# A change to a kernel

A Trainium2 kernel in Tile for eight cores. Each change is traced through the code before it is run; then its result is given, and at the end why.

## The inputs

From the reference program:

~~~python
kernel_name = 'mk_adaln_d1_jaxref_r8_09cd5b'
_drawn_inputs = setup_float32
def setup_float32(seed: int=0):
    np.random.seed(seed)
    _w = jnp.asarray
    def _L0_attn_setup():
        import jax, jax.numpy as jnp
        import numpy as np
        D = 128
        key = jax.random.key(0)
        ks = jax.random.split(key, 7)
        s = 1.0 / np.sqrt(D)
        return {'x': jax.random.normal(ks[0], (4, 256, D), dtype=jnp.float32), 'Wq': jax.random.uniform(ks[1], (D, D), jnp.float32, -s, s), 'bq': jax.random.uniform(ks[2], (D,), jnp.float32, -s, s), 'Wk': jax.random.uniform(ks[3], (D, D), jnp.float32, -s, s), 'bk': jax.random.uniform(ks[4], (D,), jnp.float32, -s, s), 'Wv': jax.random.uniform(ks[5], (D, D), jnp.float32, -s, s), 'bv': jax.random.uniform(ks[6], (D,), jnp.float32, -s, s)}
    _L0_attn_in = _L0_attn_setup()
    def _L0_ffn_setup():
        import jax, jax.numpy as jnp
        import numpy as np
        EMBED_DIM = 128
        HIDDEN_DIM = 512
        NUM_EXPERTS = 8
        TOP_K = 2
        key = jax.random.key(0)
        ks = jax.random.split(key, 4)
        std1 = float(np.sqrt(2.0 / EMBED_DIM))
        std2 = float(np.sqrt(2.0 / HIDDEN_DIM))
        x = jax.random.normal(ks[0], (1, 256, EMBED_DIM), dtype=jnp.float32)
        w_router = jax.random.normal(ks[1], (EMBED_DIM, NUM_EXPERTS), dtype=jnp.float32) * 0.02
        w1 = jax.random.normal(ks[2], (NUM_EXPERTS, EMBED_DIM, HIDDEN_DIM), dtype=jnp.float32) * std1
        b1 = jnp.zeros((NUM_EXPERTS, HIDDEN_DIM), dtype=jnp.float32)
        w2 = jax.random.normal(ks[3], (NUM_EXPERTS, HIDDEN_DIM, EMBED_DIM), dtype=jnp.float32) * std2
        b2 = jnp.zeros((NUM_EXPERTS, EMBED_DIM), dtype=jnp.float32)
        return {'x': x, 'w_router': w_router, 'w1': w1, 'b1': b1, 'w2': w2, 'b2': b2}
    _L0_ffn_in = _L0_ffn_setup()
    _L0_c = _w((lambda *s: np.random.randn(*s).astype(np.float32) * 0.05)(4, 128))
    _L0_wmod = _w((lambda *s: np.random.randn(*s).astype(np.float32) * 0.05)(128, 6 * 128) * 128 ** (-0.5))
    _d = {'L0_attn_x': _L0_attn_in['x'], 'L0_attn_Wq': _L0_attn_in['Wq'], 'L0_attn_bq': _L0_attn_in['bq'], 'L0_attn_Wk': _L0_attn_in['Wk'], 'L0_attn_bk': _L0_attn_in['bk'], 'L0_attn_Wv': _L0_attn_in['Wv'], 'L0_attn_bv': _L0_attn_in['bv'], 'L0_ffn_w_router': _L0_ffn_in['w_router'], 'L0_ffn_w1': _L0_ffn_in['w1'], 'L0_ffn_b1': _L0_ffn_in['b1'], 'L0_ffn_w2': _L0_ffn_in['w2'], 'L0_ffn_b2': _L0_ffn_in['b2'], 'L0_c': _L0_c, 'L0_wmod': _L0_wmod}
    _x0 = _d['L0_attn_x']
    _d['L0_attn_x'] = jax.random.normal(jax.random.fold_in(jax.random.key(0), 1), (4, 1024, 128), dtype=_x0.dtype)
    del _x0
    return _d
def setup_float32(seed=0):
    import zlib
    import numpy as np
    out = dict(_drawn_inputs(seed))
    spreads = {'L0_ffn_b1': (0.0, 0.8), 'L0_ffn_b2': (0.0, 0.8)}
    factors = {'L0_attn_bq': 3.924, 'L0_attn_bk': 8.0, 'L0_attn_bv': 3.66}
    for name, (base, spread) in spreads.items():
        noise = np.random.default_rng([zlib.crc32(name.encode()), seed]).standard_normal(out[name].shape)
        drawn = base * np.exp(spread * noise) if base else spread * noise
        out[name] = jnp.asarray(drawn.astype(out[name].dtype))
    for name, factor in factors.items():
        out[name] = (out[name] * factor).astype(out[name].dtype)
    return out
def setup_inputs():
    return {k: jnp.asarray(v).astype(jnp.bfloat16) for k, v in setup_float32(0).items()}
~~~

## The kernel

This version passes the check below.

~~~python
from contextlib import ExitStack
import concourse.bass as bass
from concourse import mybir
from concourse.libnrt import (
    PhysicalAddress,
    get_dma_mask_from_physical,
    logical_to_physical_core_id,
)
ACT = mybir.ActivationFunctionType
ALU = mybir.AluOpType
AX = mybir.AxisListType
BF16 = mybir.dt.bfloat16
F32 = mybir.dt.float32
U32 = mybir.dt.uint32
P = 128
D = 128
E = 8
H = 512
NC = 8
T = 4
ARMS = 256
PIECES = ((0, 2), (2, 2))
NT = 2 * T
def input_shard_spec():
    batch = ("core_a", "core_b")
    return {
        "L0_attn_x": (batch, None, None),
        "L0_c": (batch, None),
    }
def _send_plan(arm):
    rank = arm.logical % NC
    node = arm.node_id_4
    base = arm.logical - rank
    phys = [logical_to_physical_core_id(base + r, node, trn_type="TRN2") for r in range(NC)]
    masks = [get_dma_mask_from_physical(phys[r], phys[0]) for r in range(NC)]
    return rank, PhysicalAddress.from_phys(phys[0], node_id=node), masks
def kernel(tc, ins, outs):
    nc = tc.nc
    out = outs[0]
    x = ins["L0_attn_x"]
    ET = mybir.EngineType
    with ExitStack() as ctx:
        const = ctx.enter_context(tc.sbuf_pool(name="const", bufs=1))
        work = ctx.enter_context(tc.sbuf_pool(name="work", bufs=2))
        gpool = ctx.enter_context(tc.sbuf_pool(name="gpool", bufs=3))
        psT = ctx.enter_context(tc.psum_pool(name="psT", bufs=2))
        psM = ctx.enter_context(tc.psum_pool(name="psM", bufs=2))
        def big():
            return psS.tile([P, 1024], F32, name="big", tag="big")
        def stt(dtype=F32):
            return psT.tile([P, 512], dtype, name="stt", tag="stt")
        def mid(dtype=F32):
            return psM.tile([P, 512], dtype, name="mid", tag="mid")
        front = ExitStack()
        attn = ExitStack()
        ps1 = front.enter_context(tc.psum_pool(name="ps1", bufs=1))
        ps_t = [ps1.tile([P, 512], BF16, name=f"ps_t{g}", tag=f"t{g}") for g in range(3)]
        ps_x = mid()
        ps_g = ps1.tile([P, 512], F32, name="ps_g")
        every = [const.tile([P, NC, n * D], BF16, name=f"every{t0}") for t0, n in PIECES]
        for ev in every:
            nc.vector.memset(ev[:].bitcast(U32), 0)
        with tc.manual_schedule():
            junk = const.tile([P, 512], BF16, name="junk")
            nc.gpsimd.memset(junk[:], 0.5)
            ident = const.tile([P, P], BF16, name="ident")
            nc.gpsimd.memset(ident[:], 1.0)
            nc.gpsimd.affine_select(
                out=ident[:], in_=ident[:], compare_op=ALU.is_equal, fill=0.0, base=0,
                pattern=[[-1, P]], channel_multiplier=1,
            )
            epst = const.tile([P, 1], F32, name="epst")
            nc.gpsimd.memset(epst[:], 1e-5)
            one4 = const.tile([P, 4], F32, name="one4")
            nc.gpsimd.memset(one4[:, 0:4:2], 0.0)
            nc.gpsimd.memset(one4[:, 1:4:2], 1.0)
            ones = const.tile([P, P], BF16, name="ones")
            nc.gpsimd.memset(ones[:], 1.0)
            eidx = const.tile([P, E], F32, name="eidx")
            nc.gpsimd.iota(eidx[:], pattern=[[1, E]], base=0, channel_multiplier=0,
                           allow_small_or_imprecise_dtypes=True)
            mhalf = const.tile([P, 2], F32, name="mhalf")
            nc.gpsimd.memset(mhalf[:], -0.5)
            vt = const.tile([P, NT, D + 1], BF16, name="vt")
            nc.gpsimd.memset(vt[:, :, D : D + 1], 1.0)
        cc = ctx.enter_context(
            tc.collective(replica_groups=[list(range(NC))], shared_outs=[ev[:] for ev in every], sems=2)
        )
        recv = cc.sems
        with tc.manual_schedule():
            nc.scalar.preload_act_table_set("natural_log_exp_and_others")
            xs = const.tile([P, 2, T, D], BF16, name="xs")
            x_v = x.rearrange("b (h p j) d -> (b p) h j d", h=2, p=P, j=T)
            nc.sync.dma_start(out=xs[:, 0], in_=x_v[:, 0])
            nc.scalar.dma_start(out=xs[:, 1], in_=x_v[:, 1])
            ccol = const.tile([P, 1], BF16, name="ccol")
            nc.sync.dma_start(out=ccol[:], in_=ins["L0_c"].rearrange("b d -> d b"))
            wmod = const.tile([P, 6, D], BF16, name="wmod")
            nc.scalar.dma_start(out=wmod[:], in_=ins["L0_wmod"].rearrange("k (s d) -> k s d", s=6))
            wq = const.tile([P, D], BF16, name="wq")
            nc.sync.dma_start(out=wq[:], in_=ins["L0_attn_Wq"][:, :])
            wk = const.tile([P, D], BF16, name="wk")
            nc.scalar.dma_start(out=wk[:], in_=ins["L0_attn_Wk"][:, :])
            wv = const.tile([P, D], BF16, name="wv")
            nc.sync.dma_start(out=wv[:], in_=ins["L0_attn_Wv"][:, :])
            bq = const.tile([P, 1], BF16, name="bq")
            nc.sync.dma_start(out=bq[:], in_=ins["L0_attn_bq"].rearrange("(d o) -> d o", o=1))
            bvb = const.tile([P, D], BF16, name="bvb")
            nc.sync.dma_start(
                out=bvb[:], in_=ins["L0_attn_bv"].rearrange("(o d) -> o d", o=1).broadcast_to([P, D])
            )
            rank_sp = nc.sync.partition_id()
            half = rank_sp % 2
            half_pe = nc.tensor.partition_id() % 2
            xo = const.tile([P, T, D], BF16, name="xo")
            nc.sync.dma_start(
                out=xo[:],
                in_=x[:, bass.ds(half * (T * P), T * P), :].rearrange("b (p j) d -> (b p) j d", p=P),
            )
            w1 = const.tile([P, E, P, 4], BF16, name="w1")
            w2 = const.tile([P, E, 4, D], BF16, name="w2")
            wr = const.tile([P, E], BF16, name="wr")
            b1 = const.tile([P, E, 4], BF16, name="b1")
            b2 = const.tile([E, D], BF16, name="b2")
            for g in range(0, E, 2):
                nc.sync.dma_start(
                    out=w2[:, g : g + 2],
                    in_=ins["L0_ffn_w2"][g : g + 2].rearrange("e (p c) d -> p e c d", p=P),
                )
                if g == 0:
                    nc.sync.dma_start(out=b2[:], in_=ins["L0_ffn_b2"][:, :])
                    nc.sync.dma_start(out=wr[:], in_=ins["L0_ffn_w_router"][:, :])
                    nc.sync.dma_start(out=b1[:], in_=ins["L0_ffn_b1"].rearrange("e (p c) -> p e c", p=P))
                nc.sync.dma_start(
                    out=w1[:, g : g + 2],
                    in_=ins["L0_ffn_w1"][g : g + 2].rearrange("e d (p c) -> d e p c", p=P),
                )
            ce = const.tile([P, 1], F32, name="ce")
            nc.scalar.activation(out=ce[:], in_=ccol[:], func=ACT.Exp, scale=-1.0)
            xt = xs[:].rearrange("p h j d -> p (h j) d")
            st = const.tile([P, NT, 6], F32, name="st")
            mean = const.tile([P, NT], F32, name="mean")
            var = const.tile([P, NT], F32, name="var")
            dif = const.tile([P, NT], F32, name="dif")
            rstd = const.tile([P, NT], F32, name="rstd")
            lnv = const.tile([P, NT], F32, name="lnv")
            sc = const.tile([P, P], BF16, name="sc")
            def bn(t):
                nc.vector.bn_stats(out=st[:, t], in_=xt[:, t])
            def agg0(g):
                s = slice(g * 4, g * 4 + 4)
                nc.vector.tensor_tensor(out=dif[:, s], in0=st[:, s, 1], in1=st[:, s, 4], op=ALU.subtract)
                nc.vector.tensor_tensor(out=mean[:, s], in0=st[:, s, 1], in1=st[:, s, 4], op=ALU.add)
                nc.vector.tensor_tensor(out=var[:, s], in0=st[:, s, 2], in1=st[:, s, 5], op=ALU.add)
            def agg1(g):
                s = slice(g * 4, g * 4 + 4)
                nc.vector.scalar_tensor_tensor(
                    out=dif[:, s], in0=dif[:, s], scalar=32.0, in1=dif[:, s], op0=ALU.mult, op1=ALU.mult
                )
                nc.vector.tensor_scalar(
                    out=mean[:, s], in0=mean[:, s], scalar1=0.5, scalar2=None, op0=ALU.mult
                )
            def agg2(g):
                s = slice(g * 4, g * 4 + 4)
                nc.vector.tensor_tensor(out=var[:, s], in0=var[:, s], in1=dif[:, s], op=ALU.add)
                nc.scalar.activation(out=lnv[:, s], in_=var[:, s], func=ACT.Ln, scale=1.0 / D, bias=epst[:])
                nc.scalar.activation(out=rstd[:, s], in_=lnv[:, s], func=ACT.Exp, scale=-0.5)
            def warm(k, n=512, dst=None):
                dst = ps_x if dst is None else dst
                for _ in range(k):
                    nc.tensor.matmul(dst[:, 0:n], lhsT=junk[:, 0:P], rhs=junk[:, 0:n], start=True, stop=True)
            warm(6)
            ps_w = mid()
            nc.tensor.matmul(ps_w[:, 0:128], lhsT=wq[:], rhs=wk[:], start=True, stop=True)
            nc.tensor.matmul(ps_w[:, 128:129], lhsT=wk[:], rhs=bq[:], start=True, stop=True)
            mqk = const.tile([P, D], BF16, name="mqk")
            uq = const.tile([P, 1], F32, name="uq")
            ps_v = stt(BF16)
            nc.tensor.transpose(ps_v[:, 0:128], wv[:], ident[:])
            warm(2)
            for t in range(5):
                bn(t)
            agg0(0)
            bn(5)
            agg1(0)
            bn(6)
            agg2(0)
            nc.scalar.copy(out=mqk[:], in_=ps_w[:, 0:128])
            nc.scalar.copy(out=uq[:], in_=ps_w[:, 128:129])
            bn(7)
            nc.vector.tensor_scalar(out=ce[:], in0=ce[:], scalar1=1.0, scalar2=None, op0=ALU.add)
            agg0(1)
            nc.vector.reciprocal(out=ce[:], in_=ce[:])
            agg1(1)
            nc.vector.tensor_scalar(
                out=sc[:], in0=ccol[:].to_broadcast([P, P]), scalar1=ce[:], scalar2=None, op0=ALU.mult
            )
            agg2(1)
            ps_m = stt()
            for i, s in enumerate((0, 1, 3, 4)):
                nc.tensor.matmul(ps_m[:, i : i + 1], lhsT=wmod[:, s], rhs=sc[:, 0:1], start=True, stop=True)
            for i, s in enumerate((2, 5)):
                nc.tensor.matmul(ps_g[:, i * D : i * D + D], lhsT=sc[:], rhs=wmod[:, s], start=True, stop=True)
            modc = const.tile([P, 4], F32, name="modc")
            gsg = const.tile([P, 2, D], F32, name="gsg")
            gab = const.tile([P, 2, D], F32, name="gab")
            gate = const.tile([P, 2, D], F32, name="gate")
            def gate_op(i, step):
                raw = ps_g[:, i * D : i * D + D]
                if step == 0:
                    nc.vector.tensor_scalar(
                        out=gsg[:, i], in0=raw, scalar1=0.0, scalar2=-0.5, op0=ALU.is_ge, op1=ALU.add
                    )
                elif step == 1:
                    nc.vector.scalar_tensor_tensor(
                        out=gab[:, i], in0=raw, scalar=4.0, in1=gsg[:, i], op0=ALU.mult, op1=ALU.mult
                    )
                else:
                    nc.vector.scalar_tensor_tensor(
                        out=gate[:, i], in0=gab[:, i], scalar=0.5, in1=gsg[:, i], op0=ALU.max, op1=ALU.mult
                    )
            xn = const.tile([P, NT, D], BF16, name="xn")
            hT = const.tile([P, NT, P], BF16, name="hT")
            groups = ((0, 4), (4, 2), (6, 2))
            def xn_tile(t):
                nc.vector.tensor_scalar(
                    out=xn[:, t], in0=xt[:, t], scalar1=mean[:, t : t + 1], scalar2=rstd[:, t : t + 1],
                    op0=ALU.subtract, op1=ALU.mult,
                )
                g = 0 if t < 4 else (t - 4) // 2 + 1
                i = t - groups[g][0]
                nc.tensor.transpose(ps_t[g][:, i * P : (i + 1) * P], xn[:, t], ident[:])
            def modulate(g):
                t0, n = groups[g]
                dst = hT[:, t0 : t0 + n]
                src = ps_t[g][:, 0 : n * P].rearrange("p (j t) -> p j t", j=n)
                if g < 2:
                    nc.scalar.activation(
                        out=dst, in_=src, func=ACT.Identity, scale=modc[:, 1:2], bias=modc[:, 0:1]
                    )
                else:
                    nc.vector.tensor_scalar(
                        out=dst, in0=src, scalar1=modc[:, 1:2], scalar2=modc[:, 0:1], op0=ALU.mult, op1=ALU.add
                    )
            for t in range(8):
                xn_tile(t)
                if t == 1:
                    nc.vector.tensor_tensor(out=modc[:], in0=ps_m[:, 0:4], in1=one4[:], op=ALU.add)
                if t == 3:
                    modulate(0)
                if t == 5:
                    modulate(1)
                warm(1, 128)
            gate_op(0, 0)
            modulate(2)
            gate_op(0, 1)
            warm(2)
            gate_op(0, 2)
            xb = const.tile([P, T, D], F32, name="xb")
            gbv = const.tile([P, D], F32, name="gbv")
            nc.gpsimd.tensor_tensor(out=gbv[:], in0=bvb[:], in1=gate[:, 0], op=ALU.mult)
            for t in range(T):
                nc.gpsimd.tensor_tensor(out=xb[:, t], in0=xo[:, t], in1=gbv[:], op=ALU.add)
            hTf = hT[:].rearrange("p t q -> p (t q)")
            ps_q0, ps_q1 = mid(), mid()
            nc.tensor.matmul(ps_q0[:, 0:P], lhsT=mqk[:], rhs=hTf[:, bass.ds(half_pe * (T * P), P)],
                             start=True, stop=True)
            nc.tensor.matmul(ps_q1[:, 0 : 3 * P], lhsT=mqk[:], rhs=hTf[:, bass.ds(half_pe * (T * P) + P, 3 * P)],
                             start=True, stop=True)
            qT = const.tile([P, T * P], BF16, name="qT")
            nc.vector.tensor_scalar(
                out=qT[:, 0:P], in0=ps_q0[:, 0:P], scalar1=uq[:], scalar2=None, op0=ALU.add
            )
            wvT = const.tile([P, D], BF16, name="wvT")
            nc.vector.tensor_tensor(out=wvT[:], in0=ps_v[:, 0:128], in1=gate[:, 0], op=ALU.mult)
            nc.scalar.activation(out=qT[:, P:512], in_=ps_q1[:, 0 : 3 * P], func=ACT.Identity, bias=uq[:])
            for i in range(3):
                gate_op(1, i)
            gbb = const.tile([P, D], BF16, name="gbb")
            nc.gpsimd.tensor_copy(out=gbb[:], in_=gate[:, 1])
            b2g = const.tile([E, D], BF16, name="b2g")
            nc.gpsimd.tensor_tensor(out=b2g[:], in0=b2[:], in1=gbb[0:E, :], op=ALU.mult)
            w2g = const.tile([P, E, 4, D], BF16, name="w2g")
            def gate_w2(e):
                for c in range(4):
                    nc.gpsimd.tensor_tensor(out=w2g[:, e, c], in0=w2[:, e, c], in1=gbb[:], op=ALU.mult)
            for e in range(5):
                gate_w2(e)
            x1 = const.tile([P, T, D], F32, name="x1")
            h2T = const.tile([P, T, P], BF16, name="h2T")
            dgs, pTs, pso = {}, {}, {}
            s2 = const.tile([P, T, 6], F32, name="s2")
            mv = const.tile([P, T, 2], F32, name="mv")
            ve = const.tile([P, T], F32, name="ve")
            r2 = const.tile([P, T], F32, name="r2")
            rs = const.tile([P, T], F32, name="rs")
            nmx = const.tile([P, T], F32, name="nmx")
            def scores(t):
                ps_s = big()
                for g in range(2):
                    nc.tensor.matmul(
                        ps_s[:, g * 512 : (g + 1) * 512], lhsT=qT[:, t * P : (t + 1) * P],
                        rhs=hTf[:, g * 512 : (g + 1) * 512], start=True, stop=True,
                    )
                nc.vector.tensor_reduce(
                    out=nmx[:, t : t + 1], in_=ps_s[:], axis=AX.X, op=ALU.max, negate=True
                )
            def diag(t):
                dgs[t] = work.tile([P, P], BF16, name="dg", tag="dg")
                nc.scalar.activation(out=dgs[t][:], in_=ident[:], func=ACT.Identity, scale=nmx[:, t : t + 1])
            def scores_t(t, between=None):
                pT = work.tile([P, NT, P], BF16, name="pT", tag="pT")
                for g in range(2):
                    ps_st = stt()
                    for k in range(4):
                        o = ps_st[:, k * P : (k + 1) * P]
                        nc.tensor.matmul(o, lhsT=hT[:, g * 4 + k], rhs=qT[:, t * P : (t + 1) * P],
                                         start=True, stop=False)
                        nc.tensor.matmul(o, lhsT=ones[:], rhs=dgs[t][:], start=False, stop=True)
                    nc.scalar.activation(
                        out=pT[:, g * 4 : g * 4 + 4].rearrange("p t q -> p (t q)"), in_=ps_st[:], func=ACT.Exp
                    )
                    if g == 0 and between is not None:
                        diag(between)
                pTs[t] = pT
            def attend(t):
                ps_o = mid()
                for kt in range(NT):
                    nc.tensor.matmul(
                        ps_o[:, 0 : D + 1], lhsT=pTs[t][:, kt], rhs=vt[:, kt], start=(kt == 0), stop=(kt == NT - 1)
                    )
                pso[t] = ps_o
            def ln2(t, steps):
                c = slice(t, t + 1)
                for step in steps:
                    if step == "r":
                        nc.vector.reciprocal(out=rs[:, c], in_=pso[t][:, D : D + 1])
                    elif step == "x":
                        nc.vector.scalar_tensor_tensor(
                            out=x1[:, t], in0=pso[t][:, 0:D], scalar=rs[:, c], in1=xb[:, t],
                            op0=ALU.mult, op1=ALU.add,
                        )
                    elif step == "s":
                        nc.vector.bn_stats(out=s2[:, t], in_=x1[:, t])
                    elif step == "a":
                        nc.vector.bn_aggr(out=mv[:, t], in_=s2[:, t])
                    elif step == "v":
                        nc.vector.tensor_scalar(
                            out=ve[:, c], in0=mv[:, t, 1:2], scalar1=1e-5, scalar2=None, op0=ALU.add
                        )
                        nc.gpsimd.tensor_tensor(out=r2[:, c], in0=ve[:, c], in1=mhalf[:, 0:1], op=ALU.pow)
                    else:
                        xn2 = work.tile([P, D], BF16, name="xn2", tag="xn2")
                        nc.vector.tensor_scalar(
                            out=xn2[:], in0=x1[:, t], scalar1=mv[:, t, 0:1], scalar2=r2[:, c],
                            op0=ALU.subtract, op1=ALU.mult,
                        )
                        if t % 2 == 0:
                            ps_h[t // 2] = stt(BF16)
                        nc.tensor.transpose(
                            ps_h[t // 2][:, (t % 2) * P : (t % 2 + 1) * P], xn2[:], ident[:]
                        )
            ps_h = {}
            def ln2_out(g):
                nc.vector.tensor_scalar(
                    out=h2T[:, 2 * g : 2 * g + 2],
                    in0=ps_h[g][:, 0 : 2 * P].rearrange("p (t q) -> p t q", t=2),
                    scalar1=modc[:, 3:4], scalar2=modc[:, 2:3], op0=ALU.mult, op1=ALU.add,
                )
            front.close()
            psS = attn.enter_context(tc.psum_pool(name="psS", bufs=2, reuse_waits="tile"))
            scores(0)
            scores(1)
            ps_vv = [stt() for _ in range(2)]
            for t in range(NT):
                nc.tensor.matmul(ps_vv[t // 4][:, (t % 4) * P : (t % 4 + 1) * P], lhsT=hT[:, t], rhs=wvT[:],
                                 start=True, stop=True)
            diag(0)
            for g in range(2):
                nc.scalar.copy(
                    out=vt[:, g * 4 : g * 4 + 4, 0:D], in_=ps_vv[g][:].rearrange("p (t d) -> p t d", t=4)
                )
            scores(2)
            scores_t(0, between=1)
            scores(3)
            scores_t(1, between=2)
            attend(0)
            scores_t(2, between=3)
            attend(1)
            ln2(0, "rxsav")
            ln2(1, "rx")
            scores_t(3)
            nc.scalar.preload_act_table_set("gelu_apprx_tanh_and_others")
            ln2(0, "n")
            ln2(1, "sav")
            gate_w2(5)
            attend(2)
            attend(3)
            ln2(2, "rx")
            ln2(1, "n")
            ln2(2, "s")
            ln2_out(0)
            ln2(2, "av")
            ln2(3, "rxsav")
            for e in range(6, 8):
                gate_w2(e)
            mine = [const.tile([P, n, D], BF16, name=f"mine{t0}") for t0, n in PIECES]
            acc = const.tile([P, T, D], F32, name="acc")
            wt = const.tile([P, T, E], F32, name="wt")
            h2f = h2T[:].rearrange("p t q -> p (t q)")
            gts = {}
            def up_part(u, part):
                e, t0, n = u
                if u not in gts:
                    gts[u] = gpool.tile([P, 4, T * P], BF16, name="gt", tag="gt")
                w = n * P
                for i in range(2):
                    c = part * 2 + i
                    ps = psF.tile([P, 512], F32, name="up", tag="up")
                    nc.tensor.matmul(ps[:, 0:w], lhsT=w1[:, e, :, c],
                                     rhs=h2f[:, t0 * P : t0 * P + w], start=True, stop=True)
                    nc.scalar.activation(
                        out=gts[u][:, c, 0:w], in_=ps[:, 0:w], func=ACT.Gelu_apprx_tanh,
                        bias=b1[:, e, c : c + 1],
                    )
            ps2 = {}
            def down(u, ts):
                e, t0, n = u
                if u not in ps2:
                    ps2[u] = mid() if u == units[2] else stt()
                for t in ts:
                    for c in range(4):
                        nc.tensor.matmul(
                            ps2[u][:, t * P : (t + 1) * P], lhsT=gts[u][:, c, t * P : (t + 1) * P],
                            rhs=w2g[:, e, c], start=(c == 0), stop=(c == 3),
                        )
            def combine(u):
                e, t0, n = u
                for t in range(n):
                    tt = t0 + t
                    piece = 0 if tt < PIECES[1][0] else 1
                    nc.vector.scalar_tensor_tensor(
                        out=acc[:, tt] if e < E - 1 else mine[piece][:, tt - PIECES[piece][0]],
                        in0=ps2[u][:, t * P : (t + 1) * P], scalar=wt[:, tt, e : e + 1], in1=x1[:, tt] if e == 0 else acc[:, tt],
                        op0=ALU.mult, op1=ALU.add,
                    )
            units = [(0, 0, 2), (1, 0, 2), (0, 2, 2), (1, 2, 2)] + [(e, 0, 4) for e in range(2, 6)]
            units += [(e, t0, n) for t0, n in PIECES for e in (6, 7)]
            attn.close()
            psF = ctx.enter_context(tc.psum_pool(name="psF", bufs=4, reuse_waits="tile"))
            up_part(units[0], 0)
            up_part(units[0], 1)
            ln2(2, "n")
            warm(3, dst=stt())
            ln2(3, "n")
            ln2_out(1)
            ps_l = mid()
            up_part(units[1], 0)
            for t in range(T):
                nc.tensor.matmul(ps_l[:, t * E : (t + 1) * E], lhsT=h2T[:, t], rhs=wr[:], start=True, stop=True)
            up_part(units[1], 1)
            down(units[0], (0, 1))
            lg = const.tile([P, T, E], F32, name="lg")
            nc.vector.tensor_copy(out=lg[:], in_=ps_l[:, 0 : T * E].rearrange("p (t e) -> p t e", t=T))
            top = const.tile([P, T, E], F32, name="top")
            tix = const.tile([P, T, E], U32, name="tix")
            for t in range(T):
                nc.vector.max(out=top[:, t], in_=lg[:, t])
            ld = const.tile([P, T, E], F32, name="ld")
            nc.vector.tensor_tensor(
                out=ld[:], in0=lg[:], in1=top[:, :, 0:1].to_broadcast([P, T, E]), op=ALU.subtract
            )
            for t in range(T):
                nc.vector.max_index(out=tix[:, t], in_max=top[:, t], in_values=lg[:, t])
            th = const.tile([P, T, E], F32, name="th")
            nc.scalar.activation(out=th[:], in_=ld[:], func=ACT.Tanh, scale=0.5)
            tif = const.tile([P, T, 2], F32, name="tif")
            nc.vector.tensor_copy(out=tif[:], in_=tix[:, :, 0:2])
            den = const.tile([P, T, E], F32, name="den")
            nc.vector.tensor_scalar(out=den[:], in0=th[:], scalar1=-1.0, scalar2=1.0, op0=ALU.mult, op1=ALU.add)
            mk = const.tile([P, 2, T, E], F32, name="mk")
            eb = eidx[:].rearrange("p (o e) -> p o e", o=1).to_broadcast([P, T, E])
            for k in range(2):
                nc.vector.tensor_tensor(
                    out=mk[:, k], in0=eb, in1=tif[:, :, k : k + 1].to_broadcast([P, T, E]), op=ALU.is_equal
                )
            nc.vector.reciprocal(out=den[:], in_=den[:])
            nc.vector.tensor_tensor(out=mk[:, 0], in0=mk[:, 0], in1=mk[:, 1], op=ALU.add)
            pe = const.tile([P, T, E], F32, name="pe")
            nc.vector.scalar_tensor_tensor(out=pe[:], in0=th[:], scalar=1.0, in1=den[:], op0=ALU.add, op1=ALU.mult)
            sm = const.tile([P, T], F32, name="sm")
            nc.vector.tensor_reduce(out=sm[:], in_=pe[:], axis=AX.X, op=ALU.add)
            nc.vector.tensor_tensor(out=pe[:], in0=pe[:], in1=mk[:, 0], op=ALU.mult)
            nc.vector.reciprocal(out=sm[:], in_=sm[:])
            nc.vector.tensor_tensor(
                out=wt[:], in0=pe[:], in1=sm[:].rearrange("p (t o) -> p t o", o=1).to_broadcast([P, T, E]),
                op=ALU.mult,
            )
            wtb = const.tile([P, T, E], BF16, name="wtb")
            nc.vector.tensor_copy(out=wtb[:], in_=wt[:])
            ps_wt, ps_b = None, None
            for i in range(1, len(units)):
                u = units[i]
                ts = tuple(range(u[2]))
                nxt = units[i + 1] if i + 1 < len(units) else None
                if nxt:
                    up_part(nxt, 0)
                down(u, ts[: len(ts) // 2])
                if nxt:
                    up_part(nxt, 1)
                down(u, ts[len(ts) // 2 :])
                if i == 3:
                    for v in units[:4]:
                        combine(v)
                elif i == 4:
                    ps_wt = mid(BF16)
                    for t in range(T):
                        nc.tensor.transpose(ps_wt[0:E, t * P : (t + 1) * P], wtb[:, t], ident[:])
                    wT = const.tile([E, T, P], BF16, name="wT")
                    nc.vector.tensor_copy(out=wT[:], in_=ps_wt[0:E, :].rearrange("p (t q) -> p t q", t=T))
                    combine(u)
                elif i == 5:
                    ps_b = mid()
                    for t in range(T):
                        nc.tensor.matmul(ps_b[:, t * P : (t + 1) * P], lhsT=wT[:, t], rhs=b2g[:],
                                         start=True, stop=True)
                    combine(u)
                    nc.vector.tensor_tensor(
                        out=acc[:], in0=ps_b[:].rearrange("p (t d) -> p t d", t=T), in1=acc[:], op=ALU.add
                    )
                elif i > 5:
                    combine(u)
        out_v = out.rearrange("b (h p j) d -> p (b h) (j d)", h=2, p=P)
        for i, (t0, n) in enumerate(PIECES):
            mine_f = mine[i][:].rearrange("p t d -> p (t d)")
            for arm in tc.SwitchCoreId([mybir.EngineType.Pool], n=ARMS):
                rank, pa, masks = _send_plan(arm)
                if rank == 0:
                    if i == 0:
                        cc.wait_entry_barrier(synchronizes=[ev[:] for ev in every])
                    total = sum(bin(m).count("1") for m in masks[1:])
                    cc.wait_inc(recv[i], total, acquire=[every[i][:]])
                else:
                    cc.remote_dma(
                        every[i][:, rank], mine_f, remote_sem=recv[i],
                        pid=pa.pnc, routing_id=pa.rid, dma_engine_mask=masks[rank],
                    )
            with tc.If(rank_sp == 0):
                nc.sync.dma_start(out=out_v[:, 0, t0 * D : (t0 + n) * D], in_=mine_f)
                nc.sync.dma_start(out=out_v[:, 1:NC, t0 * D : (t0 + n) * D], in_=every[i][:, 1:NC])
~~~

## The check

Each version is built for the chip and then run in the instruction-level simulator with its race detector on. The run must end, and the outputs must be finite and agree with the reference within bounds. A version can fail by a data race, a semaphore race, a deadlock, NaN or inf, wrong values, a read of memory that it has not written, or a refusal by the build. The simulator fills memory that was never written with NaN and refuses most reads of bytes that still belong to an earlier tile. Tile gives a tile its slot at its first write; tiles of one tag take their slots in the order in which the code first writes them, while other ready work may be reordered; a deadlock over slots is found when the kernel is built.

## Change 1, to the kernel above

~~~diff
--- before.py
+++ after.py
@@ -222,11 +222,18 @@
             xn = const.tile([P, NT, D], BF16, name="xn")
             hT = const.tile([P, NT, P], BF16, name="hT")
             groups = ((0, 4), (4, 2), (6, 2))
+            nmr3 = const.tile([P, 1], F32, name="nmr3")
             def xn_tile(t):
-                nc.vector.tensor_scalar(
-                    out=xn[:, t], in0=xt[:, t], scalar1=mean[:, t : t + 1], scalar2=rstd[:, t : t + 1],
-                    op0=ALU.subtract, op1=ALU.mult,
-                )
+                if t == 3:
+                    nc.scalar.activation(
+                        out=xn[:, t], in_=xt[:, t], func=ACT.Identity, scale=rstd[:, t : t + 1], bias=nmr3[:]
+                    )
+                else:
+                    eng = nc.gpsimd if t == 7 else nc.vector
+                    eng.tensor_scalar(
+                        out=xn[:, t], in0=xt[:, t], scalar1=mean[:, t : t + 1], scalar2=rstd[:, t : t + 1],
+                        op0=ALU.subtract, op1=ALU.mult,
+                    )
                 g = 0 if t < 4 else (t - 4) // 2 + 1
                 i = t - groups[g][0]
                 nc.tensor.transpose(ps_t[g][:, i * P : (i + 1) * P], xn[:, t], ident[:])
@@ -242,6 +249,9 @@
                     nc.vector.tensor_scalar(
                         out=dst, in0=src, scalar1=modc[:, 1:2], scalar2=modc[:, 0:1], op0=ALU.mult, op1=ALU.add
                     )
+            nc.vector.scalar_tensor_tensor(
+                out=nmr3[:], in0=mean[:, 3:4], scalar=-1.0, in1=rstd[:, 3:4], op0=ALU.mult, op1=ALU.mult
+            )
             for t in range(8):
                 xn_tile(t)
                 if t == 1:
@@ -253,14 +263,7 @@
                 warm(1, 128)
             gate_op(0, 0)
             modulate(2)
-            gate_op(0, 1)
             warm(2)
-            gate_op(0, 2)
-            xb = const.tile([P, T, D], F32, name="xb")
-            gbv = const.tile([P, D], F32, name="gbv")
-            nc.gpsimd.tensor_tensor(out=gbv[:], in0=bvb[:], in1=gate[:, 0], op=ALU.mult)
-            for t in range(T):
-                nc.gpsimd.tensor_tensor(out=xb[:, t], in0=xo[:, t], in1=gbv[:], op=ALU.add)
             hTf = hT[:].rearrange("p t q -> p (t q)")
             ps_q0, ps_q1 = mid(), mid()
             nc.tensor.matmul(ps_q0[:, 0:P], lhsT=mqk[:], rhs=hTf[:, bass.ds(half_pe * (T * P), P)],
@@ -271,21 +274,16 @@
             nc.vector.tensor_scalar(
                 out=qT[:, 0:P], in0=ps_q0[:, 0:P], scalar1=uq[:], scalar2=None, op0=ALU.add
             )
-            wvT = const.tile([P, D], BF16, name="wvT")
-            nc.vector.tensor_tensor(out=wvT[:], in0=ps_v[:, 0:128], in1=gate[:, 0], op=ALU.mult)
+            gate_op(0, 1)
+            gate_op(1, 0)
+            gate_op(0, 2)
+            gate_op(1, 1)
             nc.scalar.activation(out=qT[:, P:512], in_=ps_q1[:, 0 : 3 * P], func=ACT.Identity, bias=uq[:])
-            for i in range(3):
-                gate_op(1, i)
-            gbb = const.tile([P, D], BF16, name="gbb")
-            nc.gpsimd.tensor_copy(out=gbb[:], in_=gate[:, 1])
-            b2g = const.tile([E, D], BF16, name="b2g")
-            nc.gpsimd.tensor_tensor(out=b2g[:], in0=b2[:], in1=gbb[0:E, :], op=ALU.mult)
-            w2g = const.tile([P, E, 4, D], BF16, name="w2g")
-            def gate_w2(e):
-                for c in range(4):
-                    nc.gpsimd.tensor_tensor(out=w2g[:, e, c], in0=w2[:, e, c], in1=gbb[:], op=ALU.mult)
-            for e in range(5):
-                gate_w2(e)
+            xb = const.tile([P, T, D], F32, name="xb")
+            gbv = const.tile([P, D], F32, name="gbv")
+            nc.gpsimd.tensor_tensor(out=gbv[:], in0=bvb[:], in1=gate[:, 0], op=ALU.mult)
+            for t in range(T):
+                nc.gpsimd.tensor_tensor(out=xb[:, t], in0=xo[:, t], in1=gbv[:], op=ALU.add)
             x1 = const.tile([P, T, D], F32, name="x1")
             h2T = const.tile([P, T, P], BF16, name="h2T")
             dgs, pTs, pso = {}, {}, {}
@@ -370,7 +368,20 @@
             front.close()
             psS = attn.enter_context(tc.psum_pool(name="psS", bufs=2, reuse_waits="tile"))
             scores(0)
+            wvT = const.tile([P, D], BF16, name="wvT")
+            nc.vector.tensor_tensor(out=wvT[:], in0=ps_v[:, 0:128], in1=gate[:, 0], op=ALU.mult)
+            gate_op(1, 2)
             scores(1)
+            gbb = const.tile([P, D], BF16, name="gbb")
+            nc.gpsimd.tensor_copy(out=gbb[:], in_=gate[:, 1])
+            b2g = const.tile([E, D], BF16, name="b2g")
+            nc.gpsimd.tensor_tensor(out=b2g[:], in0=b2[:], in1=gbb[0:E, :], op=ALU.mult)
+            w2g = const.tile([P, E, 4, D], BF16, name="w2g")
+            def gate_w2(e):
+                for c in range(4):
+                    nc.gpsimd.tensor_tensor(out=w2g[:, e, c], in0=w2[:, e, c], in1=gbb[:], op=ALU.mult)
+            for e in range(2):
+                gate_w2(e)
             ps_vv = [stt() for _ in range(2)]
             for t in range(NT):
                 nc.tensor.matmul(ps_vv[t // 4][:, (t % 4) * P : (t % 4 + 1) * P], lhsT=hT[:, t], rhs=wvT[:],
@@ -393,7 +404,6 @@
             nc.scalar.preload_act_table_set("gelu_apprx_tanh_and_others")
             ln2(0, "n")
             ln2(1, "sav")
-            gate_w2(5)
             attend(2)
             attend(3)
             ln2(2, "rx")
@@ -402,7 +412,7 @@
             ln2_out(0)
             ln2(2, "av")
             ln2(3, "rxsav")
-            for e in range(6, 8):
+            for e in range(2, 8):
                 gate_w2(e)
             mine = [const.tile([P, n, D], BF16, name=f"mine{t0}") for t0, n in PIECES]
             acc = const.tile([P, T, D], F32, name="acc")
@@ -450,12 +460,12 @@
             psF = ctx.enter_context(tc.psum_pool(name="psF", bufs=4, reuse_waits="tile"))
             up_part(units[0], 0)
             up_part(units[0], 1)
+            warm(3, dst=stt())
             ln2(2, "n")
-            warm(3, dst=stt())
+            up_part(units[1], 0)
             ln2(3, "n")
             ln2_out(1)
             ps_l = mid()
-            up_part(units[1], 0)
             for t in range(T):
                 nc.tensor.matmul(ps_l[:, t * E : (t + 1) * E], lhsT=h2T[:, t], rhs=wr[:], start=True, stop=True)
             up_part(units[1], 1)
~~~

### Trace

1. Hunks in order.
 - H1: new `nmr3` [P,1] F32 in `const`. `xn_tile(3)` moves to ScalarE and `xn_tile(7)` to GpSimd.
 - H2: a VectorE `scalar_tensor_tensor` writes `nmr3` before the xn loop.
 - H3: `gate_op(0,1)`, `gate_op(0,2)`, `gbv` and `xb` leave the place after `modulate(2)`.
 - H4: gate steps run after `qT[:, 0:P]` as (0,1), (1,0), (0,2), (1,1). `gbv`/`xb` follow, and `wvT`, `gbb`, `b2g`, `w2g` leave.
 - H5: after `front.close()` and `scores(0)` come `wvT` and `gate_op(1,2)`. After `scores(1)` come `gbb`, `b2g`, `w2g` and `gate_w2` for e = 0, 1.
 - H6/H7: `gate_w2(5)` goes, and the late loop becomes `range(2, 8)`.
 - H8: `warm(3, dst=stt())` moves before `ln2(2,"n")`, and `up_part(units[1],0)` before `ln2(3,"n")`. Tag `stt` (2 slots) and tag `up` (4 slots) are touched.

2. `nmr3`. It is written by `out=nmr3[:], in0=mean[:, 3:4], scalar=-1.0, in1=rstd[:, 3:4]`, placed before `for t in range(8)`, and first read inside `xn_tile(3)`. `mean[:, 3:4]` is finished by `agg1(0)` (slice 0:4, scaled by 0.5), and `rstd[:, 3:4]` by the Exp of `agg2(0)`. The value is -mean*rstd. ScalarE computes func(scale*in+bias), so the tile becomes x*rstd - mean*rstd, equal to (x-mean)*rstd up to rounding. The operands are SBUF [P,1] F32 columns starting at partition 0, so the two VectorE inputs share a quadrant.

3. Is the ScalarE order circular? Its queue reads: Ln/Exp of `agg2(0)`, `mqk`, `uq`, Ln/Exp of `agg2(1)`, xn3, `modulate(0)`, `modulate(1)`. xn3 waits for `nmr3` on VectorE, which needs only the first Exp. VectorE then does t = 0, 1, `modc`, 2, 4, 5, 6. `modc` needs `ps_m` from TensorE, whose matmuls precede the transposes. No VectorE item before `modulate(2)` waits for xn3. The dependencies run one way.

4. `xn_tile(7)` on GpSimd. Input `xt[:, 7]`, output `xn[:, 7]`, and scalars `mean[:, 7:8]`, `rstd[:, 7:8]` are all SBUF, so the PSUM ban does not apply. The scalars come from `agg1(1)` and `agg2(1)`. Each core handles its own 16 partitions, and the only Pool results involved are per-partition. The Trainium skill does not list a GpSimd tensor_scalar among its examples; it describes ordinary elementwise work on that engine, and no printed rule excludes subtract/mult with F32 pointers. A small builder risk is carried forward. The transpose for t=7 reads `xn[:, 7]` through tracked accesses, and `modulate(2)` follows transposes 6 and 7.

5. Gate steps. Step 0 writes `gsg[:, i]`, step 1 writes `gab[:, i]` from `gsg[:, i]` and `ps_g`, and step 2 writes `gate[:, i]`. For i=0 the order is 0, 1, 2 with (1,0) between the last two; for i=1 it is (1,0), (1,1), (1,2). The slices for the two indices are disjoint. `gbv` reads `gate[:, 0]` after `gate_op(0, 2)` in the text, `wvT` likewise, and `gbb` reads `gate[:, 1]` after `gate_op(1, 2)`. Each read has its writer earlier in the text.

6. Does `gate_op(1,2)` read `ps_g` after `front.close()`? The function always forms `raw = ps_g[:, i * D : i * D + D]`, but the step-2 instruction uses `in0=gab[:, i]` and `in1=gsg[:, i]`. No instruction touches the bank. The last PSUM reader for i=1 is `gate_op(1, 1)`, placed before the close. Whether forming a slice of a closed tile is itself rejected is not shown by a printed line; no access is recorded by it.

7. Banks at the change of pools. psT 2 + psM 2 + ps1 4 (three `ps_t` and `ps_g`) = 8. `psS` wants 2 x 4 KiB = 4 banks, the ones of ps1. `scores(0)` and `scores(1)` between them wait for the readers of `ps_t` and `ps_g`: `modulate(0..2)` and `gate_op(1,1)`. The VectorE readers stand ahead of `scores(0)`'s reduce on the same queue, and the ScalarE readers wait for nothing from `scores(0)`. This closes without a cycle.

8. `ps_v` lives longer now. The `stt` tiles so far are `ps_v` and `ps_m`, both slots. The next ones are the two `ps_vv`. `ps_v` is read for the last time by `wvT`, now after `scores(0)` but before the first `ps_vv` write. TensorE: scores(0), scores(1), then the `ps_vv` matmuls. VectorE: reduce 0, `wvT`, `gate_op(1,2)`, reduce 1. `wvT` waits on nothing from scores(1), so the `ps_vv` slot is released, and the matmul waits for `wvT` anyway.

9. Tag `mid`. `ps_q0` and `ps_q1` take the slots of `ps_w`, freed by the `mqk`/`uq` copies, and of `ps_x`, whose last writes are the retained `warm(2)` before them. The later `mid` order is unchanged.

10. `w2g` coverage. `range(2)` gives 0, 1 and `range(2, 8)` gives 2..7: eight experts, each once, four chunks each. The first reader is `down(units[0])` with e=0, after all of them in text. The Pool queue holds the `r2` powers for t = 0..3 before e=2..7. Those wait for `ve`, which rests on attention and not on `w2g`. `xb` precedes `gbb` on Pool, so `ln2(0,"x")` is not held behind a later item. `b2g` precedes its read at i=5.

11. Tag `stt` at the end. The sequence is now `ps_h[0]`, warm tile, `ps_h[1]`, `ps2[units[0]]`, `ps2[units[1]]`, `ps2[units[3]]` and onward. The warm tile takes the slot freed by the last Exp of `scores_t(3)`. `ps_h[1]` can follow `ps_h[0]`, released by `ln2_out(0)`, already earlier on VectorE. `ps2[units[0]]` follows the warm tile, which has no reader. `ps2[units[1]]` needs `ln2_out(1)`, which depends on the transposes of tiles 2 and 3, earlier on TensorE. Could the third, `ps2[units[3]]`, hang? Its slot comes from `combine(units[0])`, which needs `wt` and `ps2[units[0]]` only; nothing on VectorE ahead of it needs unit 3. Closed by those operands.

12. `up_part(units[1],0)` earlier. It reads columns 0:256 of `h2f`, that is t = 0, 1, written by `ln2_out(0)`. It takes `up` tiles 5 and 6, waiting for the Gelus of tiles 1 and 2, which need only unit 0. `gts` order is unchanged. The transpose of t=3 behind it is merely delayed.

13. Weighing. No faulty access has been found. The riskiest new access is the late `ps_v` read, closed by `wvT` being both the last reader of that tile and the operand of the matmuls that reuse the slot. The remaining doubts are the GpSimd form and the unused `raw` slice after the close, either of which would show as a build refusal. The forecast is that the check is passed.

Verdict before the run: it passes the check (chance of passing: 87 in 100).

### Result

The version passed the check.

## Why change 1 passed

A near version deadlocked:

~~~text
concourse.bass_interp.DeadlockException: Deadlock detected!
Core 0, ins I-312, BassTilePoolBoundary (release boundary of pool ps1) from kernel.py::368 deadlocked waiting for instruction I-325, InstTensorScalarPtr from kernel.py::215 to complete in instruction I-312
Core 0, ins I-312, BassTilePoolBoundary (release boundary of pool ps1) from kernel.py::368 deadlocked waiting for instruction I-324, InstTensorScalarPtr from kernel.py::211 to complete in instruction I-312
Core 0, ins I-312, BassTilePoolBoundary (release boundary of pool ps1) from kernel.py::368 deadlocked waiting for instruction I-1508, BassTileRelease from test.py::544 to start in instruction I-312
[cut]
~~~

From that version to this one:

~~~diff
--- before.py
+++ after.py
@@ -276,7 +276,7 @@
             )
             gate_op(0, 1)
+            gate_op(1, 0)
             gate_op(0, 2)
-            wvT = const.tile([P, D], BF16, name="wvT")
-            nc.vector.tensor_tensor(out=wvT[:], in0=ps_v[:, 0:128], in1=gate[:, 0], op=ALU.mult)
+            gate_op(1, 1)
             nc.scalar.activation(out=qT[:, P:512], in_=ps_q1[:, 0 : 3 * P], func=ACT.Identity, bias=uq[:])
             xb = const.tile([P, T, D], F32, name="xb")
@@ -369,7 +369,8 @@
             psS = attn.enter_context(tc.psum_pool(name="psS", bufs=2, reuse_waits="tile"))
             scores(0)
+            wvT = const.tile([P, D], BF16, name="wvT")
+            nc.vector.tensor_tensor(out=wvT[:], in0=ps_v[:, 0:128], in1=gate[:, 0], op=ALU.mult)
+            gate_op(1, 2)
             scores(1)
-            for i in range(3):
-                gate_op(1, i)
             gbb = const.tile([P, D], BF16, name="gbb")
             nc.gpsimd.tensor_copy(out=gbb[:], in_=gate[:, 1])
~~~

The place most easily broken is the pool change. `psS` with `bufs=2` of [P,1024] F32 needs four banks, and with `psT` and `psM` holding the other four they must be those of `ps1`, `ps_g` among them. The two `big` tiles of `scores(0)` and `scores(1)` fill all four, so those two steps cannot both run until every reader of `ps_g` has run.

The deciding rule comes from the message: the boundary instruction at the release of `ps1` waits for the pool's accessors. In the near version `gate_op(1, 0)` and `gate_op(1, 1)`, both taking `raw` from `ps_g`, stood after `scores(1)`. The block stands inside `tc.manual_schedule()`, which keeps VectorE in the written order, so they queued behind the `scores` reductions, which need the banks. The boundary waited for them, and they waited behind the reductions, whose two `big` tiles take the bank of `ps_g` too. The message names two `InstTensorScalarPtr`, one at each `ps_g`-reading branch, and a `BassTileRelease`; these are the i=1 steps, since their numbers, I-324 and I-325, come after the boundary's I-312, and the near version has only i=1 gate steps after the close.

Here `gate_op(1, 0)` and `gate_op(1, 1)` stand among the gate steps after `qT[:, 0:P]`, before `front.close()`. Only `gate_op(1, 2)` follows it, and its operands are `gab[:, i]` and `gsg[:, i]`, both SBUF. `wvT` also moved, but it reads `ps_v` of `psT`, which stays open, so it bears on neither outcome.

On a chip. No chip run of this version is shown, and a pass in the simulator leaves that open.

The trace in hindsight. The forecast was right. Steps 6 and 7 decided it: the last read of `ps_g` is `gate_op(1, 1)`, before the close, and 2 + 2 + 4 banks force `psS` onto the banks of `ps1`. The "only" in step 11 leaves out `x1`, which `combine(units[0])` also reads; `x1` is written earlier on VectorE, so the conclusion stands. The pass settles two open doubts for the builder: the GpSimd `tensor_scalar` of step 4 is accepted, and forming `raw` after the close in step 6 is harmless. Both had rested on builder behaviour not printed.

To carry over. When instructions move across the close of a PSUM pool whose banks the next pool takes, check which operands each one really reads: inside `tc.manual_schedule()`, any reader of a bank of the old pool must stand before the first user of that bank in the new one on its queue.
